# A change to a kernel

A Trainium2 kernel in raw Bass. Each change is traced through the code before it is run; then its result is given, and at the end why.

## The inputs

From the reference program:

~~~python
kernel_name = 'mk_sandwich_d2_jaxref_r4_243eb2'
~~~

The reference program's inputs, by name, type and shape:

~~~text
L0_attn_hidden_states: float32 [2, 1024, 512]
L0_attn_Wq: float32 [512, 512]
L0_attn_Wk: float32 [512, 512]
L0_attn_Wv: float32 [512, 512]
L0_attn_Wo: float32 [512, 512]
L0_ffn_w_gate: float32 [2048, 512]
L0_ffn_w_up: float32 [2048, 512]
L0_ffn_w_down: float32 [512, 2048]
L1_attn_q_a_w: float32 [384, 512]
L1_attn_q_a_ln_w: float32 [384]
L1_attn_q_b_w: float32 [3072, 384]
L1_attn_kv_a_w: float32 [192, 512]
L1_attn_kv_a_ln_w: float32 [128]
L1_attn_kv_b_w: float32 [4096, 128]
L1_attn_o_w: float32 [512, 2048]
L1_ffn_w_gate_up: float32 [4096, 512]
L1_ffn_w_proj: float32 [512, 2048]
~~~

## The kernel

This version passes the check below. Parts that the changes do not touch are left out, as marked.

~~~python
from contextlib import ExitStack
import numpy as np
import concourse.bass as bass
from concourse import mybir
F32 = mybir.dt.float32
F32R = mybir.dt.float32r
BF16 = mybir.dt.bfloat16
ACT = mybir.ActivationFunctionType
ALU = mybir.AluOpType
AX = mybir.AxisListType
P = 128
D = 512
KT = D // P
B, S = 2, 1024
TB = S // P
NT = B * TB
SPAN = 512
QT = SPAN // P
EPS_LN = 1e-5
MASKED = -1e30
NH = 16
GROUP_HEADS = 4
HD0 = D // NH
HALF0 = HD0 // 2
HID = 4 * D
HG = 256
NG = HID // HG
NOPE, ROPE, VD, LAT, QL = 128, 64, 128, 128, 384
# ... lines 29 to 33 left out
GROUP = 64
THREE = [(0, 0), (0, 1), (1, 0)]
def wait(eng, sem, value):
    if isinstance(value, int) and value <= 0:
        return
    eng.wait_ge(sem, value)
# ... lines 40 to 42 left out
    def sb(self, name, shape, dt=F32, side="left"):
        return self.ctx.enter_context(self.nc.sbuf_tensor(f"{self.tag}_{name}", shape, dt, side=side))
    def ps(self, name, shape, dt=F32):
        return self.ctx.enter_context(self.nc.psum_tensor(f"{self.tag}_{name}", shape, dt))
    def sem(self, name):
        handle = self.nc.alloc_semaphore(name=f"{self.tag}_{name}")
        self.sems.append(handle)
        return handle
def f32(ap):
    return ap.bitcast(F32)
def constants(nc, m, ident, ident_bf, mask_bf):
    mask = m.sb("mask", [P, P])
# ... lines 55 to 69 left out
def transpose_weights(nc, m, ident, jobs, loads, stores=()):
# ... lines 71 to 117 left out
def norm_transposed(nc, m, ident, src, tiles, xT_hl, loads=()):
    x = m.sb("x", [P, tiles, D])
    RING, LAG = 4, 2
# ... lines 121 to 132 left out
        m.sem(x) for x in ("normed", "turned", "high_done", "low_done", "eps_set"))
# ... lines 134 to 197 left out
def residual(nc, m, tiles, src, dst, y_of):
    RING, LAG = 4, 2
# ... lines 200 to 210 left out
    with nc.Block() as block:
        @block.sync
        def _(sp):
            def load(g):
                sp.dma_start(x[:, g % 2 * QT:(g % 2 + 1) * QT, :],
                             src[g * SPAN:(g + 1) * SPAN, :].rearrange("(t p) d -> p t d", p=P)).then_inc(loaded[g % 2], 16)
# ... lines 217 to 258 left out
def project_residual_norm(nc, m, ident, tiles, src, dst, oT, WoT_hl, xT_hl):
# ... lines 260 to 275 left out
    with nc.Block() as block:
        @block.sync
        def _(sp):
            def load(g):
                sp.dma_start(x[:, g % 2 * QT:(g % 2 + 1) * QT, :],
                             src[g * SPAN:(g + 1) * SPAN, :].rearrange("(t p) d -> p t d", p=P)).then_inc(loaded[g % 2], 16)
# ... lines 282 to 336 left out
        def _(dve):
# ... lines 338 to 345 left out
            def inverse(which, t):
# ... lines 347 to 412 left out
def front_layer0(nc, m, ident, src, weights, rope, qk_dram, v_dram, v32_dram):
    XR = 4
    x = m.sb("x", [P, NT, D])
    raw = m.sb("raw", [P, 3, KT, D])
# ... lines 417 to 455 left out
    with nc.Block() as block:
        @block.sync
        def _(sp):
# ... lines 459 to 461 left out
            def store_pair(pair):
                b, first = divmod(2 * pair, TB)
# ... lines 464 to 479 left out
            for t in range(NT):
                b, tt = divmod(t, TB)
# ... lines 482 to 554 left out
        def _(dve):
# ... lines 556 to 569 left out
            def rotate(t, w):
                tt = t % TB
                src = bank[:, t % 2, w, :].rearrange("p (h j d) -> p h j d", h=NH, j=2)
# ... lines 573 to 627 left out
LAG = 3
# ... lines 629 to 632 left out
U = len(UNITS)
# ... lines 634 to 640 left out
    for kt in kts:
# ... lines 642 to 667 left out
    for kind, _, e in steps_layer0():
        if kind in "MN":
# ... lines 670 to 672 left out
def attention_layer0(nc, m, ident, ident_bf, mask, qk_dram, v_dram, v32_dram, sums_dram, inverse_dram, out, next_load):
# ... lines 674 to 686 left out
    inverse = m.sb("inverse", [P, 2, S])
# ... lines 688 to 704 left out
    with nc.Block() as block:
        @block.sync
        def _(sp):
# ... lines 708 to 755 left out
            for i in range(FIRST, HEADS * U + 24):
# ... lines 757 to 777 left out
                group, late = divmod(i - (U * (GROUP_HEADS - 1) + 8 + LAG), U * GROUP_HEADS)
# ... lines 779 to 791 left out
        def _(pe):
            pe.wait_ge(rows_set, 1)
            for kind, i, n in steps_layer0():
# ... lines 795 to 809 left out
                elif kind == "N":
# ... lines 811 to 813 left out
                    pe.transpose(mbank[0:TB, slot, 0:P], negmax[:, n % 2, :], ident[:, :]).then_inc(m_full, 1)
# ... lines 815 to 861 left out
        def _(dve):
# ... lines 863 to 866 left out
            def invert(group):
                dve.wait_ge(sums_loaded[group % 2], 16 * (group // 2 + 1))
                nc.vector.reciprocal(sums[:, group % 2, :], sums[:, group % 2, :]).then_inc(inverted, 1)
            done = 0
            for kind, i, n in steps_layer0():
                if kind == "M":
# ... lines 873 to 878 left out
                    nc.vector.tensor_reduce(to, mbank[:, u % 2, 0:wide], AX.X, ALU.max, negate=True).then_inc(m_done, 1)
# ... lines 880 to 883 left out
                elif kind == "N":
# ... lines 885 to 889 left out
                    nc.vector.tensor_tensor(negmax_hl[0:TB, n % 2, 1, :], mbank[0:TB, u % 2, 0:P],
                                            f32(negmax_hl[0:TB, n % 2, 0, :]), ALU.subtract).then_inc(m_done, 1)
                elif kind == "O":
# ... lines 893 to 900 left out
                    nc.vector.tensor_tensor(out[j * HD0:(j + 1) * HD0, g, s * SPAN:(s + 1) * SPAN],
                                            obank[2 * HD0:3 * HD0, s, :], o_rows[2 * HD0:3 * HD0, h % 2, s, :],
                                            ALU.add).then_inc(o_done, 1)
                group, late = divmod(i - (U * (GROUP_HEADS - 1) + 8 + LAG), U * GROUP_HEADS)
# ... lines 905 to 910 left out
        def _(pool):
            nc.gpsimd.memset(ones[:, :], 1.0).then_inc(ones_set, 1)
            def scale(group):
# ... lines 914 to 920 left out
            for kind, i, n in steps_layer0():
                if kind == "L" and n % U not in IN_FP32:
# ... lines 923 to 925 left out
                    nc.gpsimd.tensor_tensor(probs_hl[:, r, 1, 0:wide], probs[:, r, 0:wide],
                                            f32(probs_hl[:, r, 0, 0:wide]), ALU.subtract).then_inc(low_done, 1)
                group, late = divmod(i - (U * (GROUP_HEADS - 1) + 8 + LAG), U * GROUP_HEADS)
                if kind == "P" and late == 14 and 0 <= group < GROUPS - 1:
                    scale(group)
                    done = group + 1
            for group in range(done, GROUPS):
                scale(group)
# ... lines 934 to 949 stand in the diff
    follows = last_unit is None or u < last_unit
    nh, ns = divmod(u + 1, 2)
    ev, later = [], []
    if s == 1 and more(h + 2):
        ev.append(("G", h + 2, 0, 0))
    for kt in range(QT * (s + 1)):
        ev.append(("T", h, s, kt))
        ev += later
        later = []
        if follows:
            ev += [("S", nh, ns, n) for n in SCORES_AT[s][kt]]
            later = [("R", nh, ns, n) for n in SCORES_AT[s][kt]]
        if kt:
            ev.append(("P", h, s, kt - 1))
        if u > 0:
# ... lines 965 to 971 stand in the diff
    return ev
def first_events():
    ev = []
    for h in range(2):
        ev += [("G", h, 0, 0)] + [("X", h, 0, n) for n in range(4)]
    for n in range(QT):
        ev += [("S", 0, 0, n)] + ([("R", 0, 0, n - 1)] if n else [])
    return ev + [("R", 0, 0, QT - 1)] + unit_events(0, None)
def last_events(units):
# ... lines 981 to 987 stand in the diff
    for kind, h, s, n in events:
        now = dict(seen)
        if kind in "TXY":
            slot = now["slot"] = uses % WORK
            uses += 1
            seen[slot] = seen[slot] + 1
            sources[kind, h, s, n] = slot, seen[slot]
        if kind == "P":
            now["source"] = sources["T", h, s, n]
        yield kind, h, s, n, now
# ... lines 998 to 1004 stand in the diff
        return {**{k: sum(e[0] == k for e in ev) for k in kinds}, **{i: uses // WORK for i in slots}}
    start, per = counts(first), counts(body)
    run(numbered(first, {k: 0 for k in start}), 0)
    with eng.Fori(0, turns - 1) as it:
# ... lines 1009 to 1015 stand in the diff
    RPT = 3
    S_AHEAD = 2
    scores = m.ps("scores", [P, S_AHEAD, 2 * SPAN])
    work = m.ps("work", [P, WORK, SPAN])
# ... lines 1020 to 1022 left out
    row = m.sb("row", [P, 3, 4 * QT])
    q_stage = m.sb("q_stage", [P, TB, 2 * ROPE], F32R)
    q_stack = m.sb("q_stack", [P, 2, S], F32R)
    ones = m.sb("ones", [P, 1])
    qa_hl = m.sb("qa_hl", [P, 2, 2, S], F32R)
# ... lines 1028 to 1042 stand in the diff
    max_done = m.sem("max_done")
    exp_done = m.sem("exp_done")
    inverse_done = m.sem("inverse_done")
    turned_high = m.sem("turned_high")
    values_done = m.sem("values_done")
# ... lines 1048 to 1055 left out
    wabs_loaded = [m.sem(f"wabs_loaded{i}") for i in range(2)]
    wov_loaded = [m.sem(f"wov_loaded{i}") for i in range(2)]
    def tile_of(s, n):
        first = sum(QT * s + i + 1 for i in range(n))
        return first, QT * s + n + 1
# ... lines 1061 to 1100 stand in the diff
        def run(events, it):
            for kind, h, s, n, seen in events:
                hp = h % 2
                if kind in "TXY":
                    slot = seen["slot"]
                    pe.wait_ge(work_free[slot], seen[slot] + 1)
                if kind == "X":
                    if n < 2:
                        if n == 0:
                            pe.wait_ge(wabs_loaded[hp], 16 * (it * (HB // 2) + h // 2 + 1))
# ... lines 1111 to 1115 left out
                    else:
                        if n == 2:
                            pe.wait_ge(staged, head_of(it, h) + 1)
# ... lines 1119 to 1142 left out
                elif kind == "T":
                    if n == 0:
                        pe.wait_ge(exp_done, seen["O"] * QT + QT + S_AHEAD)
                    for i in range(max(0, n - QT * s), QT):
                        first, _ = tile_of(s, i)
# ... lines 1148 to 1159 left out
                elif kind == "Y":
                    pe.wait_ge(o_read, seen["O"] + 1)
                    if s == 0 and n == 0:
                        pe.wait_ge(wov_loaded[hp], 16 * (it * (HB // 2) + h // 2 + 1))
# ... lines 1164 to 1169 left out
    def _(act):
        act.sem_inc(exp_done, S_AHEAD)
        def run(events, it):
            for kind, h, s, n, seen in events:
                hp, slot = h % 2, seen.get("slot")
                if kind == "S":
                    first, wide = tile_of(s, n)
# ... lines 1177 to 1181 left out
                elif kind == "T":
# ... lines 1183 to 1185 left out
                    nc.scalar.copy(pT_hl[:, ring(n, s), 0, c:SPAN], work[:, slot, c:SPAN]).then_inc(turned_high, 1)
                elif kind == "X" and n < 3:
                    act.wait_ge(work_full[slot], seen[slot] + 1)
                    if n < 2:
                        nc.scalar.copy(qa_hl[:, hp, 0, n * SPAN:(n + 1) * SPAN], work[:, slot, :]).then_inc(x_high, 1)
                    else:
                        nc.scalar.copy(q_stack[:, hp, 0:SPAN], work[:, slot, :]).then_inc(work_free[slot], 1)
                elif kind == "O":
                    act.wait_ge(values_done, seen["P"] + RPT)
# ... lines 1195 to 1204 stand in the diff
        for i in range(WORK):
            dve.sem_inc(work_free[i], 1)
        dve.sem_inc(o_read, 1)
        nc.vector.memset(out[:, :, :], 0.0).then_inc(zeroed, 1)
        dve.wait_ge(zeroed, 1)
        def run(events, it):
            for kind, h, s, n, seen in events:
                hp, slot = h % 2, seen.get("slot")
                row_slot = (hp * 2 + s) * QT + n
                if kind == "S":
                    _, wide = tile_of(s, n)
                    dve.wait_ge(scores_full, seen["S"] + 1)
                    nc.vector.tensor_reduce(row[:, 0, row_slot:row_slot + 1], scores[:, n % S_AHEAD, 0:wide * P],
                                            AX.X, ALU.max, negate=True).then_inc(max_done, 1)
# ... lines 1219 to 1222 left out
                elif kind == "T":
# ... lines 1224 to 1226 left out
                    nc.vector.tensor_tensor(pT_hl[:, r, 1, c:SPAN], work[:, slot, c:SPAN], f32(pT_hl[:, r, 0, c:SPAN]),
                                            ALU.subtract).then_inc(work_free[slot], 1)
                elif kind == "X" and n < 2:
                    cols = slice(n * SPAN, (n + 1) * SPAN)
                    dve.wait_ge(x_high, 2 * head_of(it, h) + n + 1)
                    nc.vector.tensor_tensor(qa_hl[:, hp, 1, cols], work[:, slot, :], f32(qa_hl[:, hp, 0, cols]),
                                            ALU.subtract).then_inc(work_free[slot], 1)
# ... lines 1234 to 1236 left out
                elif kind == "Y":
                    dve.wait_ge(work_full[slot], seen[slot] + 1)
                    dve.wait_ge(inverse_done, seen["Y"] + 1)
                    t = QT * s + n
                    nc.vector.scalar_tensor_tensor(out=out[:, t, :], in0=work[:, slot, :],
                                                   scalar=row[:, 2, row_slot:row_slot + 1], in1=out[:, t, :],
                                                   op0=ALU.mult, op1=ALU.add).then_inc(work_free[slot], 1)
                elif kind == "O":
# ... lines 1245 to 1268 stand in the diff
    @block.gpsimd
# ... lines 1270 to 1278 stand in the diff
        def run(events, it):
            for kind, h, s, n, seen in events:
                if kind == "G":
                    for i in range(WORK):
                        pool_wait(work_full[i], seen[i])
                    x = src["qpe"][:, :, bass.ds(head_of(it, h) * ROPE, ROPE)]
                    nc.gpsimd.tensor_tensor(q_stage[:, :, 0:ROPE], x, ones[:, :, None].to_broadcast([P, TB, ROPE]),
                                            ALU.mult).then_inc(copied, 1)
# ... lines 1287 to 1311 stand in the diff
            ev.append(("H", half, sp, ht))
            if sp >= 1:
# ... lines 1314 to 1328 stand in the diff
        run(numbered(events, at), turn)
        at = {k: at[k] + count(events)[k] for k in kinds}
    per = count(body)
    with eng.Fori(1, NG // 2 - 1) as it:
# ... lines 1333 to 1339 stand in the diff
    raw = m.sb("raw", [P, 2, 3, WC], F32 if ternary is None else BF16)
    wT = m.sb("wT", [P, 2, PARTS, 3, WC], F32R)
    silu = m.sb("silu", [P, HT, SPAN])
    hid = m.sb("hid", [P, HT, SPAN])
    h_hl = m.sb("h_hl", [P, 2, HT, 2, SPAN], F32R)
    gbank = m.ps("gbank", [P, HT, SPAN])
    ubank = m.ps("ubank", [P, HT, SPAN])
    ybank = m.ps("ybank", [P, 2, SPAN])
    if ternary is None:
        wbank, turn_ident = m.ps("wbank", [P, 2, SPAN]), ident
    else:
# ... lines 1351 to 1356 stand in the diff
    w_high = m.sem("w_high")
    w_read = m.sem("w_read")
    g_full, u_full = m.sem("g_full"), m.sem("u_full")
    silu_done = m.sem("silu_done")
    hid_done = m.sem("hid_done")
# ... lines 1362 to 1366 left out
    def blocks(half, i):
        w, sub = divmod(i, HT)
        if w < 2:
            tile = raw[:, half, w, :].rearrange("p (h d) -> p h d", h=HT)
            return [tile[:, sub, c * P:(c + 1) * P] for c in range(KT)]
        tile = raw[:, half, 2, :].rearrange("p (o c) -> p o c", o=KT)
        return [tile[:, o, sub * P:(sub + 1) * P] for o in range(KT)]
    def turned_to(half, part, i):
        w, sub = divmod(i, HT)
        if w < 2:
            return wT[:, half, part, w, :].rearrange("p (c h) -> p c h", c=KT)[:, :, sub * P:(sub + 1) * P]
# ... lines 1378 to 1383 stand in the diff
        def load(g, half, again):
            if again:
                sp.wait_ge(w_full, WBANKS * (g - 1))
            for w, src in ((0, gate), (1, up)):
                sp.dma_start(raw[:, half, w, :].rearrange("p (h d) -> p h d", h=HT),
                             src[bass.ds(g * HG, HG), :].rearrange("(h p) d -> p h d", p=P)
                             ).then_inc(loaded[half], 16)
# ... lines 1391 to 1401 stand in the diff
    def _(pe):
        pe.sem_inc(y_full, 1)
        def run(events, it):
            for kind, half, a, b, seen in events:
                if kind == "W":
                    to = 1 - half
                    if a == 0:
                        pe.wait_ge(loaded[to], load_count(it, half))
# ... lines 1410 to 1424 left out
                elif kind == "D":
                    if b == 0:
                        pe.wait_ge(h_low, seen["K"] + HT)
                    pe.wait_ge(y_read, seen["D"] + 1)
                    steps = [(ht, ha, wa) for ht in range(HT) for ha, wa in pairs]
                    for n, (ht, ha, wa) in enumerate(steps):
                        last = pe.matmul(ybank[:, b % 2, :], h_hl[:, a % 2, ht, ha, b * P:(b + 1) * P],
# ... lines 1432 to 1438 stand in the diff
            act.sem_inc(w_read, 2)
        def run(events, it):
            for kind, half, a, b, seen in events:
                if kind == "W":
                    act.wait_ge(w_full, seen["W"] + 1)
                    nc.scalar.copy(turned_to(1 - half, 0, a), bank_view(a)
                                   ).then_inc(w_high if ternary is None else w_read, 1)
                elif kind == "H":
                    act.wait_ge(g_full, seen["H"] + 1)
                    nc.scalar.activation(silu[:, b, :], gbank[:, b, :], ACT.Silu).then_inc(silu_done, 1)
                elif kind == "K":
                    act.wait_ge(hid_done, seen["K"] + 1 + HT)
                    if ternary is not None:
                        act.wait_ge(sq_added, seen["K"] + 1)
# ... lines 1453 to 1459 stand in the diff
            dve.sem_inc(w_read, 2)
        else:
            dve.sem_inc(h_low, HT)
        dve.sem_inc(hid_done, HT)
        dve.sem_inc(y_read, 2)
        dve.wait_ge(zeroed, 1)
        def run(events, it):
            for kind, half, a, b, seen in events:
                if kind == "W" and ternary is None:
                    dve.wait_ge(w_high, seen["W"] + 1)
                    nc.vector.tensor_tensor(turned_to(1 - half, 1, a), bank_view(a), f32(turned_to(1 - half, 0, a)),
                                            ALU.subtract).then_inc(w_read, 1)
                elif kind == "H":
# ... lines 1473 to 1475 left out
                    nc.vector.tensor_tensor(hid[:, b, :], silu[:, b, :], ubank[:, b, :], ALU.mult
                                            ).then_inc(hid_done, 1)
                elif kind == "K" and ternary is not None:
                    dve.wait_ge(h_high, seen["K"] + 1)
                    nc.vector.tensor_tensor(h_hl[:, a % 2, b, 1, :], hid[:, b, :], f32(h_hl[:, a % 2, b, 0, :]),
                                            ALU.subtract).then_inc(h_low, 1)
                elif kind == "D":
# ... lines 1483 to 1489 stand in the diff
        if ternary is None:
            pool.sem_inc(h_low, HT)
        else:
            pool.sem_inc(sq_added, 1)
# ... lines 1494 to 1499 stand in the diff
                    pool.wait_ge(squared, seen["K"] + 2)
                    tok = slice(a * SPAN, (a + 1) * SPAN)
                    nc.gpsimd.tensor_tensor(squares[:, tok], squares[:, tok], sq[:, :], ALU.add).then_inc(sq_added, 1)
                elif kind == "K":
# ... lines 1504 to 1510 stand in the diff
    root = m.sb("root", [P, NT])
    inv = m.sb("inv", [P, NT])
    bank = m.ps("bank", [P, NT])
    ready, summed, rooted, inverted, scaled = (m.sem(x) for x in ("ready", "summed", "rooted", "inverted", "scaled"))
    with nc.Block() as block:
        @block.vector
        def _(dve):
            nc.vector.memset(ones[:, :], 1.0).then_inc(ready, 1)
            nc.vector.memset(eps[:, :], EPS_F32).then_inc(ready, 1)
            dve.wait_ge(rooted, 1)
            nc.vector.reciprocal(inv[:, :], root[:, :]).then_inc(inverted, 1)
            dve.wait_ge(inverted, 1)
            for t in range(NT):
                nc.vector.tensor_scalar(acc[:, t, :], acc[:, t, :], inv[:, t:t + 1], None, ALU.mult).then_inc(scaled, 1)
            dve.wait_ge(scaled, NT)
        @block.tensor
        def _(pe):
            pe.wait_ge(ready, 2)
# ... lines 1529 to 1532 left out
        def _(act):
            act.wait_ge(ready, 2)
            act.wait_ge(summed, 1)
            nc.scalar.activation(root[:, :], bank[:, :], ACT.Sqrt, bias=eps[:, 0:1], scale=1.0 / HID).then_inc(rooted, 1)
def absorbed_weights(nc, m, q_nope, k_b, v_b, owT, wabs_dram, wov_dram):
    wabs = m.sb("wabs", [P, 2, 2, 3, LAT], F32R)
    wov = m.sb("wov", [P, 2, 2, D], F32R)
# ... lines 1540 to 1543 left out
    with nc.Block() as block:
# ... lines 1545 to 1553 left out
        def pieces(h):
            par = h % 2
# ... lines 1556 to 1558 left out
        def _(act):
            for h in range(NH):
                wait(act, stored[h % 2], 32 * (h // 2))
                for n, scale, src, hi, lo in pieces(h):
                    act.wait_ge(full, n + 1)
                    nc.scalar.activation(hi, src, ACT.Copy, scale=scale).then_inc(high, 1)
        @block.vector
        def _(dve):
            for h in range(NH):
                for n, scale, src, hi, lo in pieces(h):
                    dve.wait_ge(high, n + 1)
                    nc.vector.scalar_tensor_tensor(out=lo, in0=src, scalar=scale, in1=f32(hi), op0=ALU.mult,
                                                   op1=ALU.subtract).then_inc(low, 1)
        @block.sync
        def _(sp):
            for h in range(NH):
                par = h % 2
                sp.wait_ge(low, 2 * h + 2)
                sp.dma_start(wabs_dram[h], f32(wabs[:, par])).then_inc(stored[par], 16)
                sp.dma_start(wov_dram[h], f32(wov[:, par])).then_inc(stored[par], 16)
            for par in range(2):
                sp.wait_ge(stored[par], 32 * NH // 2)
def latent_operands(nc, m, ident, xT_hl, waT, wpT, norm_w, rope, out):
    WA = QL + LAT + ROPE
    HW = WA // 2
    down = m.sb("down", [P, 2, WA])
# ... lines 1585 to 1605 left out
    with nc.Block() as block:
# ... lines 1607 to 1643 left out
        def _(act):
            act.wait_ge(eps_set, 1)
            for i in range(TB + 1):
# ... lines 1647 to 1662 left out
                if i >= 1:
# ... lines 1664 to 1669 left out
                    nc.scalar.copy(kpe[:, :, tok], kbank[:, :].rearrange("p (a t) -> p a t", a=2)).then_inc(k_read, 1)
        @block.vector
        def _(dve):
            nc.vector.memset(eps[:, :], EPS_RMS).then_inc(eps_set, 1)
            for i in range(TB + 2):
                if i < TB:
                    t = i
                    par = t % 2
# ... lines 1678 to 1680 left out
                    nc.vector.tensor_tensor(k_parts[:, par, 0, :].rearrange("p (j d) -> p j d", j=2), key,
                                            cos[:, 1, t, None, :].to_broadcast([P, 2, HALF1]), ALU.mult).then_inc(k_mul, 1)
                    for j in range(2):
                        nc.vector.tensor_tensor(k_parts[:, par, 1, j * HALF1:(j + 1) * HALF1], key[:, 1 - j, :],
                                                sin[:, 1, t, j, :], ALU.mult).then_inc(k_mul, 1)
                    dve.wait_ge(root_done, 2 * t + 2)
                    nc.vector.reciprocal(inv[:, par, :], root[:, par, :]).then_inc(inv_done, 1)
# ... lines 1688 to 1690 left out
                    for n, (a, b) in enumerate(((0, QL), (QL, QL + LAT))):
                        nc.vector.scalar_tensor_tensor(out=normed[:, par, a:b], in0=down[:, par, a:b],
                                                       scalar=inv[:, par, n:n + 1], in1=norm_w[:, a:b],
                                                       op0=ALU.mult, op1=ALU.mult).then_inc(norm_done, 1)
                if 0 <= i - 1 < TB:
# ... lines 1696 to 1698 left out
                    nc.vector.tensor_tensor(qT_hl[:, 1, :, tok], tbank[:, 0:QL].rearrange("p (j t) -> p j t", j=3),
                                            f32(qT_hl[:, 0, :, tok]), ALU.subtract).then_inc(t_low, 1)
                    nc.vector.tensor_tensor(kT_hl[:, 1, tok], tbank[:, QL:QL + P], f32(kT_hl[:, 0, tok]),
                                            ALU.subtract).then_inc(t_low, 1)
                if i >= 2:
# ... lines 1704 to 1706 left out
                    src = pbank[:, :, :].rearrange("p a (h j d) -> p (a h) j d", j=2, d=HALF1)
# ... lines 1708 to 1717 left out
        def _(pool):
            for i in range(TB + 2):
                if i < TB:
                    t = i
                    par = t % 2
                    pool.wait_ge(k_mul, 3 * t + 3)
                    nc.gpsimd.tensor_tensor(k_parts[:, par, 2, :], k_parts[:, par, 0, :], k_parts[:, par, 1, :],
                                            ALU.add).then_inc(k_sum, 1)
# ... lines 1726 to 1731 left out
                    nc.gpsimd.tensor_tensor(k_stage[:, par, 1, 0:ROPE], k_parts[:, par, 2, :],
                                            f32(k_stage[:, par, 0, 0:ROPE]), ALU.subtract).then_inc(k_high, 1)
                    pool.wait_ge(k_high, 3 * t + 3)
                    nc.gpsimd.tensor_tensor(k_stage[:, par, 1, ROPE:2 * ROPE], k_parts[:, par, 2, :],
                                            f32(k_stage[:, par, 0, 0:ROPE]), ALU.subtract).then_inc(k_staged, 1)
                    pool.wait_ge(norm_done, 2 * t + 2)
                    nc.gpsimd.tensor_copy(v_hl[:, 0, t, :], normed[:, par, QL:QL + LAT]).then_inc(v_high, 1)
                    pool.wait_ge(v_high, t + 1)
                    nc.gpsimd.tensor_tensor(v_hl[:, 1, t, :], normed[:, par, QL:QL + LAT], f32(v_hl[:, 0, t, :]),
                                            ALU.subtract).then_inc(v_low, 1)
# ... lines 1742 to 1746 left out
def two_layers(nc, a, out):
# ... lines 1748 to 1758 left out
        return nc.dram_tensor(name, shape, dt, kind="Internal").ap()
# ... lines 1760 to 1764 left out
    wabs_dram = dram("wabs_dram", [NH, P, 2, 3, LAT])
    wov_dram = dram("wov_dram", [NH, P, 2, D])
# ... lines 1767 to 1770 left out
    chunks = list(zip(tiles_of(a["L1_ffn_w_gate_up"]) + tiles_of(a["L1_ffn_w_proj"]), tiles_of(gate_up_q) + tiles_of(down_q)))
    with phase("all") as top:
        ident, mask = top.sb("ident", [P, P]), top.sb("mask", [P, P], BF16)
        ident_bf = top.sb("ident_bf", [P, P], BF16)
# ... lines 1775 to 1777 left out
        with phase("x0") as after:
# ... lines 1779 to 1785 left out
            with phase("l0") as keep:
                oT = keep.sb("oT", [P, B * KT, S])
                raw = keep.sb("raw", [P, KT, D])
                with phase("l0a") as m:
                    attention_layer0(nc, m, ident, ident_bf, mask, qk_dram, v_dram, v32_dram, sums_dram, inverse_dram, oT,
                                     (raw[:, :, :], view("L0_attn_Wo")))
                xT0 = after.sb("xT0", [P, 2, KT, NT * P], F32R, side="right")
                WoT = keep.sb("WoT", [P, 2, 1, KT, D], F32R)
                with phase("l0ot") as m:
                    transpose_weights(nc, m, ident, square_jobs(raw, WoT, 0, -1), [])
                with phase("l0o") as m:
                    tile_oT = lambda t: oT[:, t // TB * KT:(t // TB + 1) * KT, t % TB * P:(t % TB + 1) * P]
                    project_residual_norm(nc, m, ident, NT, x0, x1, tile_oT, WoT[:, :, 0], xT0)
            clear_semaphores()
# ... lines 1800 to 1806 stand in the diff
        with phase("w1") as w:
            q_nope = w.sb("q_nope", [P, NH, QL])
            k_b, v_b = w.sb("k_b", [P, NH, LAT]), w.sb("v_b", [P, NH, LAT])
            owT = w.sb("owT", [P, NH, D])
            waT = w.sb("waT", [P, 2, KT, QL + LAT + ROPE], F32R)
            wpT = w.sb("wpT", [P, 2, 3, NH * ROPE], F32R)
# ... lines 1813 to 1848 left out
        for b in range(B):
            with phase(f"l1_{b}") as keep:
                acc = keep.sb("acc", [P, TB, D])
                with phase(f"l1k{b}") as mid:
                    ops = {"qT_hl": mid.sb("qT_hl", [P, 2, 3, S], F32R), "kT_hl": mid.sb("kT_hl", [P, 2, S], F32R),
                           "kpe": mid.sb("kpe", [P, 2, S], F32R), "v_hl": mid.sb("v_hl", [P, 2, TB, LAT], F32R),
                           "qpe": mid.sb("qpe", [P, TB, NH * ROPE]), "wabs_dram": wabs_dram, "wov_dram": wov_dram}
                    with phase(f"l1x{b}") as x:
# ... lines 1857 to 1859 left out
                        wpT = x.sb("wpT", [P, 2, 3, NH * ROPE], F32R)
                        norm_w = x.sb("norm_w", [P, QL + LAT])
                        operands = [(f32(waT[:, :, :, :]), waT_dram), (f32(wpT[:, :, :, :]), wpT_dram),
                                    (norm_w[:, 0:QL], a["L1_attn_q_a_ln_w"].partition_broadcast(P)),
                                    (norm_w[:, QL:QL + LAT], a["L1_attn_kv_a_ln_w"].partition_broadcast(P))]
                        with phase(f"l1n{b}") as m:
                            norm_transposed(nc, m, ident, x2[b * S:(b + 1) * S], TB, xT,
                                            tables(cos, sin, 1) + operands)
# ... lines 1868 to 1875 stand in the diff
        with phase("f1") as keep:
            acc = keep.sb("acc", [P, NT, D])
            with phase("f1x") as x:
                squares = x.sb("squares", [P, NT * P])
                xT = x.sb("xT", [P, 2, KT, NT * P], F32R)
                with phase("f1n") as m:
                    norm_transposed(nc, m, ident, x3, NT, xT)
                with phase("f1f") as m:
                    feed_forward(nc, m, ident, xT, acc, gate_up_q[0:HID], gate_up_q[HID:2 * HID], down_q,
# ... lines 1885 to 1904 left out
    for i, (width, scale) in enumerate(((HD0, SCALE0), (ROPE, SCALE1))):
# ... lines 1906 to 1913 left out
~~~

## The check

Each version is built for the chip and then run in the instruction-level simulator with its race detector on. The run must end, and the outputs must be finite and agree with the reference within bounds. A version can fail by a data race, a semaphore race, a deadlock, NaN or inf, wrong values, a read of memory that it has not written, or a refusal by the build. The simulator fills memory that was never written with NaN and refuses most reads of bytes that still belong to an earlier tile.

## Change 1, to the kernel above

~~~diff
--- before.py
+++ after.py
@@ -934,16 +934,6 @@
             pool.wait_ge(scaled, 2 * GROUPS)
 SCORES_AT = [[[0], [1, 2], [3], []], [[0, 1], [], [2], [], [3], [], [], []]]
 OUTPUTS_AT = [[[], [], [0, 1], [2, 3]], [[0], [1], [2], [3], [], [], [], []]]
-CHUNK_OF_UNIT = {1: 0, 2: 1, 3: 2}
-CHUNKS = len(CHUNK_OF_UNIT)
-NGR = D // GROUP
-def chunk_events(u, kt):
-    ev = []
-    if u in CHUNK_OF_UNIT and kt < 4:
-        ev.append(("ABCE"[kt], 0, 0, CHUNK_OF_UNIT[u]))
-    if u - 1 in CHUNK_OF_UNIT and kt in (2, 3):
-        ev.append(("LM"[kt - 2], 0, 0, CHUNK_OF_UNIT[u - 1]))
-    return ev
 def unit_events(u, last_unit):
     h, s = divmod(u, 2)
     more = lambda head: last_unit is None or head <= last_unit // 2
@@ -965,7 +955,6 @@
             ev += [("Y", (u - 1) // 2, (u - 1) % 2, n) for n in OUTPUTS_AT[s][kt]]
         if s == 1 and kt >= QT and more(h + 2):
             ev.append(("X", h + 2, 0, kt - QT))
-        ev += chunk_events(u, kt)
     ev.append(("P", h, s, QT * (s + 1) - 1))
     ev += later
     ev.append(("O", h, s, 0))
@@ -981,7 +970,7 @@
     ev = []
     for u in range(1, units):
         ev += unit_events(u, units - 1)
-    return ev + [("Y", (units - 1) // 2, 1, tt) for tt in range(QT)] + [(kind, 0, 0, CHUNKS - 1) for kind in "LM"]
+    return ev + [("Y", (units - 1) // 2, 1, tt) for tt in range(QT)]
 WORK = 3
 def numbered(events, before):
     seen, uses, sources = dict(before), 0, {}
@@ -998,7 +987,7 @@
         seen[kind] = seen[kind] + 1
 def each_turn(eng, turns, units, run):
     first, body = first_events(), [e for u in range(1, units + 1) for e in unit_events(u, None)]
-    kinds, slots = "STRPGXOYABCELM", range(WORK)
+    kinds, slots = "STRPGXOY", range(WORK)
     def counts(ev):
         uses = sum(e[0] in "TXY" for e in ev)
         assert uses % WORK == 0
@@ -1009,7 +998,7 @@
         run(numbered(body, {k: start[k] + it * per[k] for k in start}), it)
     done = turns - 1
     run(numbered(last_events(units), {k: start[k] + done * per[k] for k in start}), done)
-def attention_layer1(nc, m, ident, ident_bf, mask, src, out, chunks):
+def attention_layer1(nc, m, ident, ident_bf, mask, src, out):
     HB = 2
     units = 2 * HB
     turns = NH // HB
@@ -1028,15 +1017,6 @@
     oT_hl = m.sb("oT_hl", [P, 2, 2, SPAN], F32R)
     wabs = m.sb("wabs", [P, 2, 2, 3, LAT], F32R)
     wov = m.sb("wov", [P, 2, 2, D], F32R)
-    raw = m.sb("raw", [P, CHUNKS, D])
-    wb, ratio, lower, level, diff, quant = (m.sb(n, [P, CHUNKS, D], BF16) for n in (
-        "wb", "ratio", "lower", "level", "diff", "quant"))
-    total, inverse = m.sb("total", [P, CHUNKS, NGR]), m.sb("inverse", [P, CHUNKS, NGR])
-    scale = m.sb("scale", [P, CHUNKS, NGR], BF16)
-    raw_loaded = [m.sem(f"raw_loaded{i}") for i in range(CHUNKS)]
-    quant_stored = [m.sem(f"quant_stored{i}") for i in range(CHUNKS)]
-    cast_done, total_done, scale_done, inverse_made, ratio_done, lower_done, level_done, l_step, quant_done = (m.sem(n) for n in (
-        "cast_done", "total_done", "scale_done", "inverse_made", "ratio_done", "lower_done", "level_done", "l_step", "quant_done"))
     work_full = [m.sem(f"work_full{i}") for i in range(WORK)]
     work_free = [m.sem(f"work_free{i}") for i in range(WORK)]
     scores_full = m.sem("scores_full")
@@ -1061,40 +1041,23 @@
     def ring(n, s):
         return (n + QT * s) % RPT
     head_of = lambda it, h: it * HB + h
-    in_groups = lambda x, k: x[:, k, :].rearrange("p (n g) -> p n g", g=GROUP)
-    per_group = lambda x, k: x[:, k, :, None].to_broadcast([P, NGR, GROUP])
     block = m.ctx.enter_context(nc.Block())
     @block.sync
     def _(sp):
-        def load(h):
-            par = h % 2
-            if h >= 2:
+        def load(h, par, ready=None):
+            if ready is not None:
                 sp.wait_ge(x_high, 2 * (h - 1))
-            sp.dma_start(f32(wabs[:, par]), src["wabs_dram"][h]).then_inc(wabs_loaded[par], 16)
-            if h >= 2:
+            sp.dma_start(f32(wabs[:, par]), src["wabs_dram"][bass.ds(h, 1)].rearrange("o p a k c -> p (o a) k c")
+                         ).then_inc(wabs_loaded[par], 16)
+            if ready is not None:
                 sp.wait_ge(o_high, 2 * h - 1)
-            sp.dma_start(f32(wov[:, par]), src["wov_dram"][h]).then_inc(wov_loaded[par], 16)
-        def load_chunk(c):
-            if c >= CHUNKS:
-                sp.wait_ge(cast_done, c - CHUNKS + 1)
-            sp.dma_start(raw[:, c % CHUNKS, :], chunks[c][0]).then_inc(raw_loaded[c % CHUNKS], 16)
-        def store_chunk(c):
-            sp.wait_ge(quant_done, c + 1 + CHUNKS)
-            sp.dma_start(chunks[c][1], quant[:, c % CHUNKS, :]).then_inc(quant_stored[c % CHUNKS], 16)
-        load(0)
-        load(1)
-        for c in range(CHUNKS):
-            load_chunk(c)
-        for turn in range(turns):
-            if turn + 1 < turns:
-                load(HB * turn + 2)
-                load(HB * turn + 3)
-            for c in range(CHUNKS * turn, CHUNKS * (turn + 1)):
-                store_chunk(c)
-                if turn + 1 < turns:
-                    load_chunk(c + CHUNKS)
-        for i in range(CHUNKS):
-            sp.wait_ge(quant_stored[i], 16 * (turns + 1))
+            sp.dma_start(f32(wov[:, par]), src["wov_dram"][bass.ds(h, 1)].rearrange("o p a c -> p (o a) c")
+                         ).then_inc(wov_loaded[par], 16)
+        load(0, 0)
+        load(1, 1)
+        with sp.Fori(1, NH // 2) as i:
+            for par in range(2):
+                load(2 * i + par, par, ready=True)
     @block.tensor
     def _(pe):
         pe.sem_inc(values_done, RPT)
@@ -1195,10 +1158,6 @@
                     for i in range(WORK):
                         act.wait_ge(work_full[i], seen[i])
                     nc.scalar.copy(oT_hl[:, s, 0, :], obank[:, :]).then_inc(o_high, 1)
-                elif kind == "A":
-                    act.wait_ge(raw_loaded[n], 16 * (it + 1))
-                    act.wait_ge(quant_done, seen["A"] + 1)
-                    nc.scalar.copy(wb[:, n, :], raw[:, n, :]).then_inc(cast_done, 1)
         each_turn(act, turns, units, run)
     @block.vector
     def _(dve):
@@ -1245,24 +1204,6 @@
                     dve.wait_ge(o_high, seen["O"] + 1)
                     nc.vector.tensor_tensor(oT_hl[:, s, 1, :], obank[:, :], f32(oT_hl[:, s, 0, :]),
                                             ALU.subtract).then_inc(o_read, 1)
-                elif kind == "B":
-                    dve.wait_ge(cast_done, seen["B"] + 1)
-                    nc.vector.tensor_reduce(total[:, n, :], in_groups(wb, n), AX.X, ALU.add,
-                                            apply_absolute_value=True).then_inc(total_done, 1)
-                elif kind == "C":
-                    dve.wait_ge(total_done, seen["C"] + 1)
-                    nc.vector.tensor_scalar(scale[:, n, :], total[:, n, :], 1.0 / GROUP, 1e-8, ALU.mult, ALU.max
-                                            ).then_inc(scale_done, 1)
-                elif kind == "E":
-                    dve.wait_ge(scale_done, seen["E"] + 1)
-                    nc.vector.reciprocal(inverse[:, n, :], scale[:, n, :]).then_inc(inverse_made, 1)
-                elif kind == "L":
-                    dve.wait_ge(ratio_done, seen["L"] + 1)
-                    nc.vector.tensor_scalar(lower[:, n, :], ratio[:, n, :], -0.5, None, ALU.is_lt).then_inc(lower_done, 1)
-                elif kind == "M":
-                    dve.wait_ge(lower_done, seen["M"] + 1)
-                    nc.vector.scalar_tensor_tensor(out=level[:, n, :], in0=ratio[:, n, :], scalar=0.5, in1=lower[:, n, :],
-                                                   op0=ALU.is_gt, op1=ALU.subtract).then_inc(level_done, 1)
         each_turn(dve, turns, units, run)
         for i in range(WORK):
             dve.wait_ge(work_free[i], 24 * NH // WORK + 1)
@@ -1270,9 +1211,6 @@
     def _(pool):
         nc.gpsimd.memset(ones[:, :], 1.0).then_inc(ones_set, 1)
         pool.wait_ge(ones_set, 1)
-        pool.sem_inc(quant_done, CHUNKS)
-        for i in range(CHUNKS):
-            pool.sem_inc(quant_stored[i], 16)
         def pool_wait(sem, value):
             wait(pool, sem, value)
             pool.sem_inc(passed, 1)
@@ -1287,25 +1225,19 @@
                     pool_wait(copied, seen["G"] + 1)
                     nc.gpsimd.tensor_tensor(q_stage[:, :, ROPE:2 * ROPE], x, f32(q_stage[:, :, 0:ROPE]), ALU.subtract
                                             ).then_inc(staged, 1)
-                elif kind == "E":
-                    pool_wait(inverse_made, seen["E"] + 1)
-                    nc.gpsimd.tensor_tensor(in_groups(ratio, n), in_groups(wb, n), per_group(inverse, n), ALU.mult
-                                            ).then_inc(ratio_done, 1)
-                elif kind == "M":
-                    pool_wait(level_done, seen["M"] + 1)
-                    nc.gpsimd.tensor_tensor(in_groups(ratio, n), in_groups(level, n), per_group(scale, n), ALU.mult
-                                            ).then_inc(l_step, 1)
-                    pool_wait(l_step, 2 * seen["M"] + 1)
-                    nc.gpsimd.tensor_tensor(diff[:, n, :], ratio[:, n, :], wb[:, n, :], ALU.subtract).then_inc(l_step, 1)
-                    pool_wait(l_step, 2 * seen["M"] + 2)
-                    pool_wait(quant_stored[n], 16 * (it + 1))
-                    nc.gpsimd.tensor_tensor(quant[:, n, :], wb[:, n, :], diff[:, n, :], ALU.add).then_inc(quant_done, 1)
         each_turn(pool, turns, units, run)
 HT = HG // P
 SPANS = NT // QT
 WBANKS = 3 * HT
-def group_events(half, turn_next=True, first=False, last=False):
+TURN_CHUNKS = 12
+NGR = D // GROUP
+WB, RATIO = 4, 2
+def chunk_events(e, kinds):
+    late = {"A": 0, "B": 1, "C": 1, "E": 1, "L": 2, "M": 3}
+    return [(kind, 0, 0, e - late[kind]) for kind in kinds if 0 <= e - late[kind] < TURN_CHUNKS]
+def group_events(half, turn_next=True, first=False, last=False, quantise=False):
     ev = []
+    beside = lambda kinds: chunk_events((half * SPANS + sp) * HT + ht, kinds) if quantise else []
     banks = iter([("W", half, i, 0) for i in range(WBANKS)] if turn_next else [])
     for sp in range(SPANS):
         for ht in range(HT):
@@ -1314,15 +1246,17 @@
                 ev += [e for e in [next(banks, None)] if e]
             before = (half, sp - 1) if sp else (1 - half, SPANS - 1)
             if sp or not first:
-                ev += [("D", *before, t) for t in range(ht * QT // HT, (ht + 1) * QT // HT)]
-            ev.append(("K", half, sp, ht))
+                ev += beside("AB") + [("D", *before, t) for t in range(ht * QT // HT, (ht + 1) * QT // HT)]
+            else:
+                ev += beside("AB")
+            ev += beside("C") + [("K", half, sp, ht)] + beside("EML")
     return ev + ([("D", half, SPANS - 1, t) for t in range(QT)] if last else [])
-def each_group(eng, run):
-    kinds = "HKDW"
+def each_group(eng, run, quantise):
+    kinds = "HKDWABCELM"
     opening = [("W", 1, i, 0) for i in range(WBANKS)]
-    first = group_events(0, first=True) + group_events(1)
-    body = group_events(0) + group_events(1)
-    tail = group_events(0) + group_events(1, turn_next=False, last=True)
+    first = group_events(0, first=True, quantise=quantise) + group_events(1, quantise=quantise)
+    body = group_events(0, quantise=quantise) + group_events(1, quantise=quantise)
+    tail = group_events(0, quantise=quantise) + group_events(1, turn_next=False, last=True, quantise=quantise)
     count = lambda ev: {k: sum(e[0] == k for e in ev) for k in kinds}
     at = {k: 0 for k in kinds}
     for events, turn in ((opening, None), (first, 0)):
@@ -1333,7 +1267,7 @@
         run(numbered(body, {k: at[k] + (it - 1) * per[k] for k in kinds}), it)
     done = NG // 2 - 1
     run(numbered(tail, {k: at[k] + (done - 1) * per[k] for k in kinds}), done)
-def feed_forward(nc, m, ident, xT_hl, acc, gate, up, down, ternary=None):
+def feed_forward(nc, m, ident, xT_hl, acc, gate, up, down, ternary=None, chunks=None):
     PARTS = 1 if ternary is not None else 2
     pairs = [(0, 0), (1, 0)] if ternary is not None else [(0, 0), (1, 0), (0, 1)]
     WC = KT * HG
@@ -1351,6 +1285,16 @@
         ident_bf, squares = ternary
         wbank, turn_ident = m.ps("wbank", [P, 2, 2 * SPAN], BF16), ident_bf
         sq = m.sb("sq", [P, SPAN])
+    if chunks is not None:
+        chunk = m.sb("chunk", [P, D])
+        wb, ratio = m.sb("wb", [P, WB, D], BF16), m.sb("ratio", [P, RATIO, D], BF16)
+        lower, level, quant = (m.sb(n, [P, D], BF16) for n in ("lower", "level", "quant"))
+        total, inverse = m.sb("total", [P, NGR]), m.sb("inverse", [P, NGR])
+        scale = m.sb("scale", [P, WB, NGR], BF16)
+        (chunk_loaded, cast_done, total_done, scale_done, inverse_made, ratio_done, lower_done, level_done, l_step,
+         quant_done, quant_stored) = (m.sem(n) for n in (
+            "chunk_loaded", "cast_done", "total_done", "scale_done", "inverse_made", "ratio_done", "lower_done",
+            "level_done", "l_step", "quant_done", "quant_stored"))
     loaded = [m.sem(f"loaded{i}") for i in range(2)]
     zeroed = m.sem("zeroed")
     w_full = m.sem("w_full")
@@ -1378,6 +1322,8 @@
         return wT[:, half, part, 2, sub * D:(sub + 1) * D].rearrange("p (c h) -> p c h", c=KT)
     def bank_view(i):
         return wbank[:, i % 2, 0:SPAN].rearrange("p (c h) -> p c h", c=KT)
+    in_groups = lambda x: x.rearrange("p (n g) -> p n g", g=GROUP)
+    per_group = lambda x: x[:, :, None].to_broadcast([P, NGR, GROUP])
     block = m.ctx.enter_context(nc.Block())
     @block.sync
     def _(sp):
@@ -1391,11 +1337,30 @@
             sp.dma_start(raw[:, half, 2, :].rearrange("p (o c) -> p o c", o=KT),
                          down[:, bass.ds(g * HG, HG)].rearrange("(o p) c -> p o c", p=P)
                          ).then_inc(loaded[half], 16)
+        def load_chunk(c):
+            wait(sp, cast_done, c)
+            sp.dma_start(chunk[:, :], chunks[c][0]).then_inc(chunk_loaded, 16)
+        def store_chunk(c):
+            sp.wait_ge(quant_done, c + 1 + WB)
+            sp.dma_start(chunks[c][1], quant[:, :]).then_inc(quant_stored, 16)
         load(0, 0, False)
         load(1, 1, False)
-        with sp.Fori(1, NG // 2) as i:
-            for half in range(2):
-                load(2 * i + half, half, True)
+        if chunks is None:
+            with sp.Fori(1, NG // 2) as i:
+                for half in range(2):
+                    load(2 * i + half, half, True)
+        else:
+            for g in range(2, NG + 2):
+                first = (g - 2) * TURN_CHUNKS // 2
+                for c in range(first, first + TURN_CHUNKS // 2):
+                    load_chunk(c)
+                    if c >= 3:
+                        store_chunk(c - 3)
+                    if g < NG and c == first + 2:
+                        load(g, g % 2, True)
+            for c in range(len(chunks) - 3, len(chunks)):
+                store_chunk(c)
+            sp.wait_ge(quant_stored, 16 * (len(chunks) + 1))
     def load_count(it, half):
         return 48 if it is None else 48 * (it + 1 + half)
     @block.tensor
@@ -1432,7 +1397,7 @@
                                          wT[:, half, wa, 2, ht * D:(ht + 1) * D],
                                          start=(n == 0), stop=(n == len(steps) - 1))
                     last.then_inc(y_full, 1)
-        each_group(pe, run)
+        each_group(pe, run, chunks is not None)
     @block.scalar
     def _(act):
         if ternary is not None:
@@ -1453,7 +1418,11 @@
                         nc.scalar.activation(sq[:, :], hid[:, b, :], ACT.Square).then_inc(squared, 1)
                     wait(act, y_full, seen["D"] + 1 - (b + 1) * QT // HT)
                     nc.scalar.copy(h_hl[:, a % 2, b, 0, :], hid[:, b, :]).then_inc(h_high, 1)
-        each_group(act, run)
+                elif kind == "A":
+                    act.wait_ge(chunk_loaded, 16 * (seen["A"] + 1))
+                    act.wait_ge(quant_done, seen["A"] + 1)
+                    nc.scalar.copy(wb[:, b % WB, :], chunk[:, :]).then_inc(cast_done, 1)
+        each_group(act, run, chunks is not None)
     @block.vector
     def _(dve):
         if ternary is None:
@@ -1483,7 +1452,30 @@
                     dve.wait_ge(y_full, seen["D"] + 1 + 1)
                     y = acc[:, a * QT + b, :]
                     nc.vector.tensor_tensor(y, y, ybank[:, b % 2, :], ALU.add).then_inc(y_read, 1)
-        each_group(dve, run)
+                elif kind == "B":
+                    dve.wait_ge(cast_done, seen["B"] + 1)
+                    nc.vector.tensor_reduce(total[:, :], in_groups(wb[:, b % WB, :]), AX.X, ALU.add,
+                                            apply_absolute_value=True).then_inc(total_done, 1)
+                elif kind == "C":
+                    dve.wait_ge(total_done, seen["C"] + 1)
+                    nc.vector.tensor_scalar(scale[:, b % WB, :], total[:, :], 1.0 / GROUP, 1e-8, ALU.mult, ALU.max
+                                            ).then_inc(scale_done, 1)
+                elif kind == "E":
+                    dve.wait_ge(scale_done, seen["E"] + 1)
+                    dve.wait_ge(ratio_done, seen["E"] + 1)
+                    nc.vector.reciprocal(inverse[:, :], scale[:, b % WB, :]).then_inc(inverse_made, 1)
+                elif kind == "L":
+                    dve.wait_ge(ratio_done, seen["L"] + 2)
+                    dve.wait_ge(level_done, seen["L"] + 1)
+                    nc.vector.tensor_scalar(lower[:, :], ratio[:, b % RATIO, :], -0.5, None, ALU.is_lt
+                                            ).then_inc(lower_done, 1)
+                elif kind == "M":
+                    dve.wait_ge(lower_done, seen["M"] + 1)
+                    dve.wait_ge(l_step, 2 * seen["M"] + 2)
+                    nc.vector.scalar_tensor_tensor(out=level[:, :], in0=ratio[:, b % RATIO, :], scalar=0.5,
+                                                   in1=lower[:, :], op0=ALU.is_gt, op1=ALU.subtract
+                                                   ).then_inc(level_done, 1)
+        each_group(dve, run, chunks is not None)
         dve.wait_ge(y_read, NG * NT + 2)
     @block.gpsimd
     def _(pool):
@@ -1494,6 +1486,12 @@
             nc.gpsimd.memset(squares[:, :], 0.0).then_inc(squared, 1)
             pool.wait_ge(squared, 1)
         nc.gpsimd.memset(acc[:, :, :], 0.0).then_inc(zeroed, 1)
+        if chunks is not None:
+            pool.sem_inc(quant_done, WB)
+            pool.sem_inc(quant_stored, 16)
+            pool.sem_inc(ratio_done, 1)
+            pool.sem_inc(level_done, 1)
+            pool.sem_inc(l_step, 2)
         def run(events, it):
             for kind, half, a, b, seen in events:
                 if kind == "K" and ternary is not None:
@@ -1504,7 +1502,21 @@
                     pool.wait_ge(h_high, seen["K"] + 1)
                     nc.gpsimd.tensor_tensor(h_hl[:, a % 2, b, 1, :], hid[:, b, :], f32(h_hl[:, a % 2, b, 0, :]),
                                             ALU.subtract).then_inc(h_low, 1)
-        each_group(pool, run)
+                elif kind == "E":
+                    pool.wait_ge(inverse_made, seen["E"] + 1)
+                    nc.gpsimd.tensor_tensor(in_groups(ratio[:, b % RATIO, :]), in_groups(wb[:, b % WB, :]),
+                                            per_group(inverse), ALU.mult).then_inc(ratio_done, 1)
+                elif kind == "M":
+                    r = ratio[:, b % RATIO, :]
+                    pool.wait_ge(level_done, seen["M"] + 2)
+                    nc.gpsimd.tensor_tensor(in_groups(r), in_groups(level[:, :]), per_group(scale[:, b % WB]), ALU.mult
+                                            ).then_inc(l_step, 1)
+                    pool.wait_ge(l_step, 2 * seen["M"] + 3)
+                    nc.gpsimd.tensor_tensor(r, r, wb[:, b % WB, :], ALU.subtract).then_inc(l_step, 1)
+                    pool.wait_ge(l_step, 2 * seen["M"] + 4)
+                    pool.wait_ge(quant_stored, 16 * (seen["M"] + 1))
+                    nc.gpsimd.tensor_tensor(quant[:, :], wb[:, b % WB, :], r, ALU.add).then_inc(quant_done, 1)
+        each_group(pool, run, chunks is not None)
 def scale_rows(nc, m, squares, acc):
     ones = m.sb("ones", [P, 1])
     eps = m.sb("eps", [P, 1])
@@ -1800,7 +1812,8 @@
             with phase("f0") as keep:
                 acc = keep.sb("acc", [P, NT, D])
                 with phase("f0f") as m:
-                    feed_forward(nc, m, ident, xT0, acc, a["L0_ffn_w_gate"], a["L0_ffn_w_up"], a["L0_ffn_w_down"])
+                    feed_forward(nc, m, ident, xT0, acc, a["L0_ffn_w_gate"], a["L0_ffn_w_up"], a["L0_ffn_w_down"],
+                                 chunks=chunks)
                 with phase("f0r") as m:
                     residual(nc, m, NT, x1, x2, lambda t: acc[:, t, :])
         clear_semaphores()
@@ -1868,8 +1881,7 @@
                         with phase(f"l1p{b}") as m:
                             latent_operands(nc, m, ident, xT, waT, wpT, norm_w, (cos, sin), ops)
                     with phase(f"l1a{b}") as m:
-                        attention_layer1(nc, m, ident, ident_bf, mask, ops, acc,
-                                         chunks[b * len(chunks) // B:(b + 1) * len(chunks) // B])
+                        attention_layer1(nc, m, ident, ident_bf, mask, ops, acc)
                 with phase(f"l1r{b}") as m:
                     residual(nc, m, TB, x2[b * S:(b + 1) * S], x3[b * S:(b + 1) * S], lambda t: acc[:, t, :])
             clear_semaphores()
~~~

### Trace

1. The hunks, in order.
 - Attention layer 1 loses `chunk_events`, the kinds "ABCELM", the `chunks` argument, the buffers raw/wb/ratio/lower/level/diff/quant/total/inverse/scale and their semaphores.
 - Its sync block becomes `load(h, par, ready)` with `bass.ds(h, 1)` and `sp.Fori(1, NH // 2)`.
 - `group_events` gains `quantise`; `each_group` gains the kinds "ABCELM".
 - `feed_forward` gains `chunks`: SBUF chunk, wb (4 slots), ratio (2), lower, level, quant, total, inverse, scale (4), and eleven semaphores.
 - Sync unrolls loads when chunks are given; ACT gains A; DVE gains B, C, E, L, M; Pool gains E, M and initial increments.
 - The f0 call passes `chunks=chunks`; the attention call drops it.

2. Attention removal. `return ev + [("Y", ...)]` and `kinds = "STRPGXOY"` agree. `"TXY"` counts do not include the removed kinds, so `uses % WORK` is unchanged. The removed Pool waits go only with removed buffers. `numbered` indexes `seen[kind]` only for kinds that remain. The final `dve.wait_ge(work_free[i], 24 * NH // WORK + 1)` is unaffected.

3. Attention weight loads. The old wait for h >= 2 was `x_high >= 2 * (h - 1)` and `o_high >= 2 * h - 1`; the new form has the same values with h = 2*i + par, i from 1 to 7, so h = 2..15. For h=2: x_high >= 2, so both X copies of head 0 are done and wabs[0] is read. The old order was load(2), load(3), ..., identical. The source view `"o p a k c -> p (o a) k c"` on `[1,128,2,3,128]` gives [128,2,3,128], matching `wabs[:, par]`; wov likewise gives [128,2,512]. Nothing at the end waits for the quant stores, which no longer exist here. PE waits `16 * (it * (HB // 2) + h // 2 + 1)`, a count per parity, which these loads still meet. Two loads of one parity in flight on one semaphore: load h+2 waits on x_high that follows the use of load h, so they do not mix.

4. Chunk count. Previously each batch took `len(chunks)//B`, with 3 per turn and 8 turns, so 24 each and 48 in all. Now TURN_CHUNKS = 12 per turn; NG = 2048/256 = 8, NG//2 = 4 turns; 48. First, body (it 1, 2) and tail make four turns, each with quantise. The sync loop has g in range(2, 10), first = (g-2)*6, six chunks each: 0..47. Consistent.

5. Event schedule inside one turn. e = (half*4 + sp)*2 + ht runs 0..15; SPANS = 16//4 = 4. A at e gives b = e for 0..11; B, C, E b = e-1; L b = e-2; M b = e-3, last at e = 14. All 12 complete inside a turn. b % 4 across turns: 12 % 4 = 0, so slots continue; b % RATIO likewise. The order in a slot is A, B, D, C, K, E, M, L.

6. Could the kind "A" disturb existing branches? Branches test `kind ==` W, H, D, K; the DVE's K branch has `ternary is not None`. `numbered` handles "TXY" and "P", none of which appears. The `sum` in `count` uses `kinds` with all ten.

7. Does the chunk buffer, one slot, hold? `load_chunk(c)`: `wait(sp, cast_done, c)`; A(c) waits chunk_loaded 16(c+1). Only one load is in flight, since cast_done c requires load c-1 complete. Chunk 0 waits nothing; the buffer is new in this phase. wb slot: A(c) waits `quant_done >= c + 1`, initial 4: c-3 adds done, so chunk c-4 is finished, which last read wb slot c%4. Good.

8. total, one slot. B(c) writes total; C(c-1) read it earlier on DVE, without a wait in B. B(c) waits cast_done c+1. Order on DVE: C(c-1), E(c-1) waits `scale_done >= c`, that is C(c-1)'s completion, then B(c) later. So C(c-1) complete before B(c). inverse: E(c) waits `ratio_done >= c+1` with initial 1: c Pool products done, so product c-1 read inverse. Good. scale slot c%4: C(c) writes; the last reader is Pool M(c-4) and DVE E(c-4). total_done c+1 follows cast c, which followed quant_done of c-4, and that follows M(c-4)'s first step. DVE observed cast_done in B, then total_done. Closed through ACT.

9. ratio slots. Pool E(c) writes ratio[c%2]; readers of c-2: DVE L, M and Pool M's steps. In Pool order at slot e: E(e-1), M(e-3). So E(c) at e=c+1 comes after M(c-3) at e=c and before M(c-2), which is issued at e=c+1 after E(c). With E(c) ahead of M(c-2) in the same slot, is ratio[c%2] overwritten while chunk c-2 is live?

10. Running it: slot e, `beside("EML")` gives E b=e-1, M b=e-3, L b=e-2. e=3: E(2) writes ratio[0], then M(1), L(1). M(0) was at e=3, since b = e-3 = 0. The correction is therefore needed: at e=3 E b=2, M b=0, L b=1. E(2) writes ratio[0] before M(0) reads ratio[0]. DVE M(0) reads `ratio[:, 0]` and Pool's M(0) works in ratio[0]; L(0) read it at e=2.

11. Does anything hold E(2) back? Pool E(2) waits `inverse_made >= 3`. DVE at e=3: E(2) waits scale_done 3 and `ratio_done >= 3`, meaning products 0 and 1 done; reciprocal issues; then DVE M(0) waits `lower_done >= 1` and `l_step >= 2` (initial 2), then reads ratio[0]. Pool queue at e=3: E(2), then M(0) waiting level_done 2. So Pool, in program order, writes ratio(2) into ratio[0] after inverse_made 3, while DVE M(0) reads ratio[0] with no wait between them. DVE's reciprocal precedes M(0), so the Pool write and the DVE read run side by side.

12. Values. Pool M(0) then writes `r = level*scale(0)` over ratio[0], destroying ratio 2, which L(2) at e=4 and M(2) need. So on every schedule the data are also wrong: L(2) waits `ratio_done >= 4`, already met, and reads whatever M(0) left. The check that ordering differs: `beside("EML")` calls `chunk_events(e, "EML")`, which iterates `for kind in kinds`, so E first. late: A 0, B 1, C 1, E 1, L 2, M 3, as printed. The lifetime from E(c) at e=c+1 to M(c) at e=c+3 spans three slots with E first, against RATIO = 2.

13. Waits for the remaining places. Quantities in DVE: L(c) waits `level_done >= c+1` (initial 1), c levels done, and DVE M(c-1) at e=c+2 precedes L(c) in the slot (M before L). Met. M(c) waits `l_step >= 2c+2`, both prior Pool steps; level reuse is safe. Pool M waits level_done c+2, l_step 2c+3, 2c+4, quant_stored 16(c+1) with initial 16: store c-1 done. Sync stores c-3 after load c, and load c needs cast c-1.

14. Could sync stall a cycle? A(c) waits quant_done c+1, that is quant c-4; M(c-4) needs store c-5, issued after load c-2, which needs cast c-3. A(c-3) precedes. No cycle there. The weight load for g at first+2 waits `w_full >= 6*(g-1)`; g=2: 6, the opening W's. PE W does not itself wait on a chunk semaphore. Chunk A(2) needs only e=2 in turn 0, and for g=3 the chunk 8 is at half 1. Not blocking.

15. Semaphores' extra initial increments: quant_done by Pool, quant_stored by Pool, ratio_done by Pool, level_done by Pool sem_inc and later DVE, l_step by Pool. Each is issued before anything that counts on it: L waits ratio_done+2, DVE E ratio_done+1. DVE's level_done increments come only after l_step >= 2, which follows Pool's level_done sem_inc in order. These close.

16. Operands and space. GpSimd takes SBUF only, and the operands of its new forms are all in SBUF. The new buffers per partition: chunk 2 KiB, wb 4, ratio 2, lower/level/quant 3, little else; about 11 KiB, in a phase whose total lies in left-out lines (xT0 64 KiB, acc 32, raw 24, wT 48, silu and hid 8, h_hl 16: near 192 KiB, plus ident and masks about 1). Sum in bytes: 65536+32768+24576+49152+4096+4096+16384 = 196608; new 11264+32+32+64; constants 512+256+256; total 209024 against the about 208 KiB the Trainium skill's SBUF page states as usable. It fits by under 4 KiB, unless hidden tables are live.

17. Ranking. The unordered access to ratio[0] by Pool E(2) and DVE M(0) is met in the first turn, before any output could be compared. The race detector should report it first; wrong values would stand behind it, and a space refusal is a lesser possibility. The forecast is a data race.

Verdict before the run: it fails with a data race (chance of passing: 6 in 100).

### Result

The version failed with a data race.

~~~text
RaceCondition: Single-core race (core 0)
WRITE(f0f_ratio) without proper synchronization with prior op READ(f0f_ratio) which is DVE instruction #1040, but this WRITE is only synchronized with DVE instructions through #1039.
Prior Instruction I-11820 : DVE TensorScalarPtr wait:S[f0f_l_step]>=2 out=[dt.bfloat16@f0f_level_set:[[512, 128], [1, 512]]] in=[dt.bfloat16@f0f_ratio_set:[[1024, 128], [1, 512]], 0.5, dt.bfloat16@f0f_lower_set:[[512, 128], [1, 512]]] op0=AluOpType.is_gt reverse0=False op1=AluOpType.subtract reverse1=False apply_transpose=False is_tensor_scalar_addr=False is_scalar_tensor_tensor=True is_tensor_tensor_scan=False negate_second_output=False  update:S[f0f_level_done]++1
Current Instruction I-12898 :  PL TensorTensor wait:S[f0f_inverse_made]>=3 out=[dt.bfloat16@f0f_ratio_set:[[1024, 128], [1, 512]]] in=[dt.bfloat16@f0f_wb_set+1024:[[2048, 128], [1, 512]], dt.float32@f0f_inverse_set:[[8, 128], [1, 8], [0, 64]]] op=AluOpType.mult  update:S[f0f_ratio_done]++1
~~~

## Trying a fix

Step 11 found this: the WRITE is Pool's `E` for chunk 2 (`inverse_made` >= 3), the READ is DVE's `M` for chunk 0 (`l_step` >= 2), both in `f0f_ratio` slot 0. `beside("EML")` puts `E` first; a repair must put it after `M`.

~~~diff
--- before.py
+++ after.py
@@ -1250,5 +1250,5 @@
             else:
                 ev += beside("AB")
-            ev += beside("C") + [("K", half, sp, ht)] + beside("EML")
+            ev += beside("C") + [("K", half, sp, ht)] + beside("MLE")
     return ev + ([("D", half, SPANS - 1, t) for t in range(QT)] if last else [])
 def each_group(eng, run, quantise):
@@ -1504,4 +1504,5 @@
                                             ALU.subtract).then_inc(h_low, 1)
                 elif kind == "E":
+                    pool.wait_ge(quant_done, seen["E"] + WB - 1)
                     pool.wait_ge(inverse_made, seen["E"] + 1)
                     nc.gpsimd.tensor_tensor(in_groups(ratio[:, b % RATIO, :]), in_groups(wb[:, b % WB, :]),
~~~

Pool's `M` of chunk c-2 now precedes `E` of c, and its `level_done` wait covers DVE's read. The new `quant_done` wait, c + 3 with 4 given at the start, counts the adds through c-2, all earlier in Pool's order, so it cannot stall. DVE keeps `M` before `L`, as `lower` needs. No space is added. A fault hidden behind the first, perhaps in a left-out line, is the main risk. Chance of passing: 83 in 100.

The patched version passed the check.

The passing run bears out the repair, though the patched version was not run on a chip. It cures the fault without undoing the change. The cause's "a repair must put it after `M`" is too strong: by the code, four `ratio` slots would match `WB` (not run). Pool's product gives up running ahead of `M`, and DVE's `E` now also follows `L`. Neither hunk was tested alone.

## Why change 1 failed

A ring slot may be written again only after every reader of its old chunk is done. Before the change, `ratio[:, n, :]` had as many slots as `wb`, so the one `quant_done` wait in `A`, carried through the later stages, guarded both. The change gives `wb` four slots and `ratio` two, so that wait admits a chunk two places too early for `ratio`.

A chip would be harmed too: Pool M(0) overwrites chunk 2's ratio before DVE L(2), which follows DVE M(1)'s `l_step` >= 4.

The trace in hindsight. Step 11 decided it, setting Pool E(2) against DVE M(0) with no wait between. Steps 9 and 12 supplied the slot order and the three-slot lifetime, and hold.

One false phrase: step 10, "then M(1), L(1)"; at e=3, M is b=0, as the same step then corrects.

Step 16 rested partly on left-out lines; the space doubt is settled, since the failing version built and ran and the patch adds no buffer. Step 12's second fault, wrong values, follows from the code but was not reached by the first run. The patched version does not have it, because there chunk 0 is finished before E(2) writes the slot.

To carry over. When a change interleaves pipeline stages through a small ring, list the stages in emitted order for the slot where a slot index first repeats, and check that every use of the old chunk, on every engine, is ordered before the new write.
